# A change to a kernel

A Trainium2 kernel in raw Bass. Each change is traced through the code before it is run; then its result is given, and at the end why.

## The kernel

This version passes the check below. Parts that the changes do not touch are left out, as marked.

~~~python
from contextlib import ExitStack
import concourse.bass as bass
import numpy as np
from concourse import mybir
F32 = mybir.dt.float32
F32R = mybir.dt.float32r
BF16 = mybir.dt.bfloat16
F16 = mybir.dt.float16
I32 = mybir.dt.int32
I16 = mybir.dt.int16
U16 = mybir.dt.uint16
ALU = mybir.AluOpType
ACT = mybir.ActivationFunctionType
AX = mybir.AxisListType
RMAX = bass.bass_isa.ReduceOp.max
P = 128
B, S, D = 8, 512, 512
T = S // P
C = D // P
# ... lines 20 to 35 stand in the diff
class Held:
    def __init__(self, sem):
        self.act, self.dve, self.pool, self.sp = (sem("held_" + e) for e in ("act", "dve", "pool", "sp"))
def bank_of(what):
    if what[0].endswith("_turn") and what[0] != "f_turn":
        return "ad"[what[2] % 2]
    if what[0] == "f_turn":
        return "a"
    return "d" if what[0] == "f_mm" and what[2] == 1 else None
def holds(what):
# ... lines 46 to 101 stand in the diff
        self.bi = None if pair is None else 2 * pair + par
        self.next_par = 0 if pair is None else 1 - par
        self.next_b = 0 if pair is None else (2 * pair + 1 if par == 0 else (2 * pair + 2) % B)
    def count(self, numbers, what, each=1, more=0):
        pre, per = numbers
        if self.bi is None:
            return OFF + each * pre[what] + more
        return self.bi * (each * len(per)) + each * (len(pre) + per[what]) + more + OFF
    def unit(self, u):
# ... lines 111 to 116 stand in the diff
    w_in = [sb(f"w_in{k}", [P, C, D], F32) for k in range(4)]
    w_leftT = sb("w_leftT", [P, C, P], F32)
    loaded = sem("w_loaded")
    turned = sem("w_turned")
    done = sem("w_done")
    moved = sem("w_moved")
    def pe_program(pe):
        pe.wait_ge(loaded, 16 * 4)
        for n in range(2 * C):
# ... lines 126 to 151 left out
def phase1(nc, sb, sem, held, dram, gates, banks, ident, w_ffn):
    iota = sb("iota", [P, S], F32)
    half = sb("half", [P, 1], F32)
    b0_row = sb("b0_row", [P, S], F32)
    b1_col = sb("b1_col", [P, 1], F32)
    ffn_bias = sb("ffn_bias", [P, D], F32)
    seq_i = sb("seq_i", [P, B], I32)
    seq_f = sb("seq_f", [P, B], F32)
    nbias = sb("nbias", [P, 2, 2, S], F32)
    x = sb("x", [P, 2, T, D], F32)
    kv = sb("kv", [P, 2, 2 * D], F32)
    kT = sb("kT", [P, 2, H0, S], F32R)
    v = sb("v", [P, 2, T, 3, D], BF16)
    v_rest = sb("v_rest", [P, D], F32)
    qT = [sb("q0T", [P, 2, H0, P], F32R), sb("q1T", [P, 2, H0, P], F32R)]
    parts = {j: sb("parts_" + j, [P, H0, 3, DH0], F32R) for j in ("q", "k")}
# ... lines 168 to 179 stand in the diff
    o_sb = [sb("o_sb0", [P, D], F32), sb("o_sb1", [P, D], F32)]
    ymax = sb("ymax", [P, T], F32)
    yall = dram["yall"]
    s_bank, pT_bank, o_bank, misc = banks[0:2], banks[2:4], banks[4:6], {"a": banks[6], "d": banks[7]}
    consts_in = sem("consts_in")
    gates_ready = sem("gates_ready")
    seq_ready = sem("seq_ready")
    x_in = [sem("x_in0"), sem("x_in1")]
    kv_in = [sem("kv_in0"), sem("kv_in1")]
    mask_in = sem("mask_in")
    x_store, y_store = sem("x_store"), sem("y_store")
# ... lines 191 to 193 left out
    exp_done = sem("exp_done")
    pT_ready = sem("pT_ready")
    hi_done = sem("hi_done")
    lo_done = sem("lo_done")
    pv_done = sem("pv_done")
    filled = {"a": sem("a_filled"), "d": sem("d_filled")}
    freed = {"a": sem("a_freed"), "d": sem("d_freed")}
    stats = {j: sem("stats_" + j) for j in NORMS}
    rs_step = {j: sem("rs_step_" + j) for j in NORMS}
    normed = {j: sem("normed_" + j) for j in NORMS}
    hi_part = {j: sem("hi_part_" + j) for j in parts}
    lo_part = {j: sem("lo_part_" + j) for j in parts}
    v_step = sem("v_step")
    end_step = [sem("end_step0"), sem("end_step1")]
    x_step = [sem("x_step0"), sem("x_step1")]
    f_tanh = sem("f_tanh")
    f_step = sem("f_step")
    y_max = sem("y_max")
# ... lines 212 to 214 left out
    def x_tile(place, j, t):
        if j == "q":
            layer, t = t
            par, t = (place.par, t) if layer else tile_of_q0(place, t)
        else:
            par = place.par
        return x[:, par, t, :]
    def emptied(what, place):
        if what[0] == "f_turn":
            return xnT[:, :, :].rearrange("p c i -> p (c i)"), misc["a"][:, :]
        kind, a, g = what
        bank = misc[bank_of(what)][0:ST, :].rearrange("p (k i) -> p k i", k=4)
        if kind == "k_turn":
            return kT[0:ST, place.next_par, 4 * g:4 * g + 4, P * a:P * a + P], bank
        layer, t = a
        t = t if layer else tile_of_q0(place, t)[1]
        return qT[layer][0:ST, t % 2, 4 * g:4 * g + 4, :], bank
    def wait_turned(eng, place, j, what):
        jobs = PROLOGUE if place.bi is None else JOBS
        turns = [w for w in jobs if w[0] == j + "_turn"]
        before = [w for w in turns if jobs.index(w) < jobs.index(what)]
        if not before and place.bi is None:
            return
        for k in "ad":
            w = [w for w in (before or turns) if bank_of(w) == k][-1]
            n = place.count(BANK_NO[k], w, 1, 1)
            eng.wait_ge(filled[k], n if before else n - len(BANK_NO[k][1]))
    def pe_job(pe, place, what):
        kind, k = what[0], bank_of(what)
        if kind in ("q_turn", "k_turn"):
            j, g = kind[0], what[2]
            if g == 0:
                no, w = (KV_NO, ("kv_split", what[1])) if j == "k" else (NORM_NO[j], ("norm", j, what[1]))
                pe.wait_ge(hi_part[j], place.count(no, w, 1, 1))
                pe.wait_ge(lo_part[j], place.count(no, w, 1, 1))
            pe.wait_ge(freed[k], place.count(BANK_NO[k], what))
            for n in range(4):
                h = 4 * g + n
                src = parts[j][:, h, :, :].bitcast(F32).rearrange("p a d -> p (a d)")
                last = nc.tensor.transpose(misc[k][0:ST, P * n:P * n + P], src, ident[:, :])
            last.then_inc(filled[k], 1)
        elif kind == "f_turn":
            pe.wait_ge(normed["f"], place.count(NORM_NO["f"], ("norm", "f", what[1]), 1, 1))
            pe.wait_ge(freed["a"], place.count(BANK_NO["a"], what))
            for c in range(C):
                last = nc.tensor.transpose(misc["a"][:, P * c:P * c + P], xn["f"][:, P * c:P * c + P], ident[:, :])
            last.then_inc(filled["a"], 1)
        elif kind == "f_mm":
            if what[2] == 0:
                pe.wait_ge(freed["a"], place.count(BANK_NO["a"], ("f_turn", what[1]), 1, 1))
                pe.wait_ge(freed["d"], place.count(BANK_NO["d"], ("f_mm", what[1], 1)))
            for c in range(2 * what[2], 2 * what[2] + 2):
                last = nc.tensor.matmul(misc["d"][:, :], xnT[:, c, :], w_ffn[:, c, :], start=(c == 0), stop=(c == C - 1))
            if what[2] == 1:
                last.then_inc(filled["d"], 1)
    def pe_scores(pe, place, u):
        _, layer, t, h = UNITS[u]
        if h == 0:
            job = t if layer else t - 1
            for k, g in (("a", G - 2), ("d", G - 1)):
                if job >= 0:
                    pe.wait_ge(freed[k], place.count(BANK_NO[k], ("q_turn", (layer, job), g), 1, 1))
                else:
                    pe.wait_ge(freed[k], place.bi * len(BANK_NO[k][1]) + (len(BANK_NO[k][0]) + OFF))
            if u == 0:
                pe.wait_ge(v_step, place.bi * (4 * T) + (4 * T + OFF))
        pe.wait_ge(exp_done, place.unit(u - 2))
        stacks = [2 * h, 2 * h + 1] if layer else [h]
        for n, k in enumerate(stacks):
            last = nc.tensor.matmul(s_bank[u % 2][:, :], qT[layer][0:ST, t % 2, k, :],
                                    kT[0:ST, place.par, k, :], start=(n == 0), stop=(n == len(stacks) - 1))
        last.then_inc(s_ready, 1)
    def pe_turn(pe, place, u):
        pe.wait_ge(exp_done, place.unit(u))
        pe.wait_ge(lo_done, place.unit(u - 2))
        for c in range(T):
            last = nc.tensor.transpose(pT_bank[u % 2][:, P * c:P * c + P], p[:, u % 2, P * c:P * c + P], ident[:, :])
        last.then_inc(pT_ready, 1)
    def pe_values(pe, place, u):
        k, layer, t, h = UNITS[u]
        dh = DH1 if layer else DH0
        if h == 0:
            was = SEGMENTS[k - 2]
            pe.wait_ge(end_step[was[0]], place.nth(3 * T, 3 * was[1] + 3 - (3 * T if k < 2 else 0)))
# ... lines 299 to 305 stand in the diff
    def pe_program(pe):
        for s in (s_ready, pT_ready, pv_done, *filled.values()):
            pe.sem_inc(s, OFF)
# ... lines 309 to 333 stand in the diff
            wait_turned(act, place, "k", what)
            split_high("k", kv[:, kc % 2, 0:D])
        elif bank_of(what) == "a":
            act.wait_ge(filled["a"], place.count(BANK_NO["a"], what, 1, 1))
            if kind == "f_turn":
                act.wait_ge(filled["d"], place.count(BANK_NO["d"], ("f_mm", what[1], 1)))
            out, bank = emptied(what, place)
            nc.scalar.activation(out, bank, ACT.Copy).then_inc(freed["a"], 1)
        elif kind == "f_out":
            act.wait_ge(freed["d"], place.count(BANK_NO["d"], ("f_mm", what[1], 1), 1, 1))
            nc.scalar.activation(f_out[:, :], f_out[:, :], ACT.Tanh).then_inc(f_tanh, 1)
    def high_and_low(j):
        if j == "k":
            return parts[j][:, :, 0:2, :], parts[j][:, :, 2, :]
        return parts[j][:, :, 0:3:2, :], parts[j][:, :, 1, :]
    def split_high(j, src):
        src = src.rearrange("p (h d) -> p h d", h=H0).unsqueeze(2).broadcast_to([P, H0, 2, DH0])
        nc.scalar.activation(high_and_low(j)[0], src, ACT.Copy).then_inc(hi_part[j], 1)
    def kv_loaded(place, kc):
        n = kc // 2 + 1
        return 16 * n if place.bi is None else place.bi * 32 + 16 * (2 + n)
    def act_exp(act, place, u):
        _, layer, t, h = UNITS[u]
        act.wait_ge(max_ready, place.unit(u))
        act.wait_ge(pT_ready, place.unit(u - 2))
        if h == 0:
            act.wait_ge(end_step[layer], place.nth(3 * T, 3 * t - 3))
        nc.scalar.activation(p[:, u % 2, :], s_bank[u % 2][:, :], ACT.Exp, bias=nmax[:, u % 4:u % 4 + 1], scale=-1.0,
# ... lines 362 to 386 stand in the diff
        dve.wait_ge(exp_done, place.unit(u - 4))
        dve.sem_inc(held.dve, 1)
        out = s_bank[u % 2][:, :]
        nc.vector.tensor_tensor_reduce(out, out, nbias[:, place.par, layer, :], 1.0, BIG, ALU.add, ALU.min,
# ... lines 391 to 398 stand in the diff
        if kind == "norm":
            j, t = what[1:]
            if j == "q" and t == (0, T - 1):
                par = place.next_par
                if place.bi is None:
                    dve.wait_ge(x_in[0], 16)
                else:
                    dve.wait_ge(x_in[par], place.pair * 16 + (16 if par else 32))
            elif j == "f":
                dve.wait_ge(x_step[0], place.nth(T, t + 1))
            elif j == "q" and t[0] == 1:
                dve.wait_ge(f_step, place.nth(2 * T, 2 * t[1] + 2))
            elif j == "y":
# ... lines 412 to 418 stand in the diff
            dve.wait_ge(filled["d"], place.count(BANK_NO["d"], what, 1, 1))
            out, bank = emptied(what, place)
            nc.vector.tensor_copy(out, bank).then_inc(freed["d"], 1)
        elif kind in ("end0", "end1"):
            layer, t = int(kind[3]), what[1]
            dh, heads = (DH1, H1) if layer else (DH0, H0)
            k, u = SEGMENTS.index((layer, t)), END[layer, t] - 1
            dve.wait_ge(exp_done, place.unit(u))
            nc.vector.reciprocal(rinv[layer][:, :], rsum[layer][:, t % 2, :]).then_inc(end_step[layer], 1)
            dve.wait_ge(end_step[layer], place.nth(3 * T, 3 * t + 1))
            nc.vector.tensor_scalar(rinv[layer][:, :], rinv[layer][:, :], gates[:, layer:layer + 1], None,
                                    ALU.mult).then_inc(end_step[layer], 1)
            dve.wait_ge(end_step[layer], place.nth(3 * T, 3 * t + 2))
            dve.wait_ge(pv_done, place.unit(u))
            dve.wait_ge(x_step[layer], place.nth(T, t))
            nc.vector.tensor_tensor(o_sb[layer][:, :].rearrange("p (h d) -> p h d", h=heads),
                                    o_bank[k % 2][:, :].rearrange("p (h d) -> p h d", h=heads),
                                    rinv[layer][:, :].unsqueeze(2).broadcast_to([P, heads, dh]),
                                    ALU.mult).then_inc(end_step[layer], 1)
        elif kind == "f_mm" and what[2] == 1:
            dve.wait_ge(filled["d"], place.count(BANK_NO["d"], what, 1, 1))
            dve.wait_ge(f_step, place.nth(2 * T, 2 * what[1]))
            nc.vector.tensor_tensor(f_out[:, :], misc["d"][:, :], ffn_bias[:, :], ALU.add).then_inc(freed["d"], 1)
        elif kind == "y_out":
            t = what[1]
            dve.wait_ge(normed["y"], place.count(NORM_NO["y"], ("norm", "y", t), 1, 1))
            nc.vector.tensor_reduce(yall[:, bass.ds(place.bi * T + t, 1)], xn["y"][:, :], AX.X, ALU.max,
                                    apply_absolute_value=True).then_inc(y_max, 1)
        elif kind == "bias":
            par = place.next_par
            col = seq_f[:, 0:1] if place.bi is None else seq_f[:, bass.ds(place.next_b, 1)]
            dve.wait_ge(mask_in, 16 if place.bi is None else place.bi * 16 + 32)
            nc.vector.tensor_scalar(nbias[:, par, 0, :], iota[:, :], col, MASK0, ALU.is_ge, ALU.mult).then_inc(bias_step, 1)
            nc.vector.tensor_scalar(nbias[:, par, 1, :], mask_row(par), -MASK1, MASK1, ALU.mult, ALU.add).then_inc(bias_step, 1)
            dve.wait_ge(bias_step, place.count(BIAS_NO, what, 4, 2))
            nc.vector.tensor_tensor(nbias[:, par, 0, :], nbias[:, par, 0, :], b0_row[:, :], ALU.subtract).then_inc(bias_step, 1)
            nc.vector.tensor_scalar(nbias[:, par, 1, :], nbias[:, par, 1, :], b1_col[:, 0:1], None,
                                    ALU.subtract).then_inc(bias_step, 1)
            dve.wait_ge(bias_step, place.count(BIAS_NO, what, 4, 4))
    def dve_program(dve):
        for s in (max_ready, lo_done, freed["d"], *stats.values(), y_max, bias_step):
            dve.sem_inc(s, OFF)
        for s in end_step:
            dve.sem_inc(s, OFF)
        dve.wait_ge(consts_in, N_CONSTS)
        nc.vector.tensor_copy(seq_f[:, :], seq_i[:, :]).then_inc(seq_ready, 1)
        nc.vector.memset(half[:, :], -0.5).then_inc(seq_ready, 1)
        dve.wait_ge(seq_ready, 2)
# ... lines 467 to 482 stand in the diff
        nc.gpsimd.tensor_tensor(low, src.rearrange("p (h d) -> p h d", h=H0), high[:, :, 0, :].bitcast(F32),
# ... lines 484 to 516 stand in the diff
            split_low(pool, place, "k", KV_NO, what, kv[:, kc % 2, 0:D])
            vals, out = kv[:, kc % 2, D:2 * D], v[:, place.next_par, kc]
            if place.bi is not None:
                pool.wait_ge(pv_done, place.unit(-1))
            pool.sem_inc(held.pool, 1)
            nc.gpsimd.tensor_scalar(out[:, 0, :], vals, 1.0, 1.0, ALU.mult, ALU.mult).then_inc(v_step, 1)
            pool.wait_ge(v_step, place.count(KV_NO, what, 4, 1))
            nc.gpsimd.tensor_tensor(v_rest[:, :], vals, out[:, 0, :], ALU.subtract).then_inc(v_step, 1)
            pool.wait_ge(v_step, place.count(KV_NO, what, 4, 2))
            pool.sem_inc(held.pool, 1)
            nc.gpsimd.tensor_scalar(out[:, 1, :], v_rest[:, :], 1.0, 1.0, ALU.mult, ALU.mult).then_inc(v_step, 1)
            pool.wait_ge(v_step, place.count(KV_NO, what, 4, 3))
            nc.gpsimd.tensor_tensor(out[:, 2, :], v_rest[:, :], out[:, 1, :], ALU.subtract).then_inc(v_step, 1)
            pool.wait_ge(v_step, place.count(KV_NO, what, 4, 4))
        elif kind in ("end0", "end1"):
            layer, t = int(kind[3]), what[1]
            xt = x[:, place.par, t, :]
            pool.wait_ge(end_step[layer], place.nth(3 * T, 3 * t + 3))
            nc.gpsimd.tensor_tensor(xt, xt, o_sb[layer][:, :], ALU.add).then_inc(x_step[layer], 1)
        elif kind == "f_out":
            t = what[1]
            xt = x[:, place.par, t, :]
            pool.wait_ge(f_tanh, place.nth(T, t + 1))
            pool.sem_inc(held.pool, 1)
            nc.gpsimd.tensor_scalar(f_out[:, :], f_out[:, :], gates[:, 2:3], 1.0, ALU.mult, ALU.mult).then_inc(f_step, 1)
# ... lines 542 to 559 stand in the diff
        return ap.partition_broadcast(P)
    def sp_program(sp):
        sp.sem_inc(x_store, 16)
        sp.sem_inc(y_store, 16)
        sp.dma_start(iota[:, :], dram["iota"].partition_broadcast(P)).then_inc(consts_in, 16)
        sp.dma_start(b0_row[:, :], dram["L0_xattn_b"].partition_broadcast(P)).then_inc(consts_in, 16)
        sp.dma_start(b1_col[:, :], dram["L1_xattn_b"].partition_broadcast(P)).then_inc(consts_in, 16)
        sp.dma_start(ffn_bias[:, :], dram["L0_ffn_bias"].partition_broadcast(P)).then_inc(consts_in, 16)
        sp.dma_start(seq_i[:, :], dram["itok_Bx1_68_817"].rearrange("b o -> (b o)").partition_broadcast(P)).then_inc(consts_in, 16)
# ... lines 569 to 572 left out
        for kc in range(T):
            load_kv(sp, Place(), kc)
        with sp.Fori(0, B // 2) as pair:
            for par in (0, 1):
                place = Place(pair, par)
                sp.wait_ge(x_store, place.bi * (16 * T) + 16)
                sp.wait_ge(x_step[1], place.nth(T, 0))
                sp.dma_start(x[:, 1 - par, :, :], rows(dram["x"], place.next_b)).then_inc(x_in[1 - par], 16)
                sp.wait_ge(max_ready, place.unit(-1))
                sp.dma_start(mask_row(1 - par), dram["mask_BxS2_ik0"][place.next_b].partition_broadcast(P)).then_inc(mask_in, 16)
                for what in JOBS:
                    if what[0] == "kv_split":
                        load_kv(sp, place, what[1])
                    elif what[0] == "y_out":
                        t = what[1]
                        sp.wait_ge(x_step[1], place.nth(T, t + 1))
                        sp.dma_start(dram["x_mid"][place.bi * T + t], x[:, par, t, :]).then_inc(x_store, 16)
                        sp.wait_ge(normed["y"], place.count(NORM_NO["y"], ("norm", "y", t), 1, 1))
                        sp.dma_start(dram["y_mid"][place.bi * T + t], xn["y"][:, :]).then_inc(y_store, 16)
        sp.wait_ge(x_store, 16 * (B * T + 1))
        sp.wait_ge(y_store, 16 * (B * T + 1))
    def load_kv(sp, place, kc):
        if place.bi is not None or kc >= 2:
            what = ("kv_split", kc)
            sp.wait_ge(hi_part["k"], place.count(KV_NO, what, 1, -1))
            sp.sem_inc(held.sp, 1)
            sp.wait_ge(v_step, place.count(KV_NO, what, 4, -4))
        sp.dma_start(kv[:, kc % 2, :], dram["ctx_2048"][place.next_b, P * kc:P * kc + P, :]).then_inc(kv_in[kc % 2], 16)
    return pe_program, act_program, dve_program, pool_program, sp_program
I = 1536
N_BLK = B * S // 512
# ... lines 604 to 614 left out
class Turns:
    def __init__(self, nc, sb, sem, held, name, banks, ident):
# ... lines 617 to 620 left out
        self.scale = sb(name + "_scale", [P, 2, D // WBLK], F32)
# ... lines 622 to 632 left out
    def quantise_x(self, dve, n, half_n, k, x_inv):
        dve.wait_ge(self.loaded[k], 16 * half_n + 16)
        self.nc.vector.tensor_scalar(self.raw[:, k, :], self.raw[:, k, :], x_inv[:, 0:1], ROUND,
                                     ALU.mult, ALU.add).then_inc(self.quantised, 1)
    def quantise_w(self, dve, n, half_n, n4, k):
        size, scale, inv = self.size[:, k, :], self.scale[:, k, :], self.inv[:, k, :]
# ... lines 639 to 643 left out
        self.nc.vector.tensor_scalar(scale, size, 1.0 / WMAX, TINY, ALU.mult, ALU.max).then_inc(self.w_step, 1)
        dve.wait_ge(self.w_step, n4 + 2 + OFF)
        self.nc.vector.reciprocal(inv, scale).then_inc(self.w_step, 1)
        dve.wait_ge(self.w_step, n4 + 3 + OFF)
        blocks = self.raw[:, k, :].rearrange("p (b w) -> p b w", w=WBLK)
        self.nc.vector.tensor_tensor(blocks, blocks, inv.unsqueeze(2).broadcast_to([P, D // WBLK, WBLK]),
                                     ALU.mult).then_inc(self.w_step, 1)
# ... lines 651 to 653 left out
    def restore_x(self, pool, n, k):
# ... lines 655 to 657 left out
        self.nc.gpsimd.tensor_scalar(self.src[:, k, :], self.raw[:, k, :], -ROUND, 1.0, ALU.add,
                                     ALU.mult).then_inc(self.restored, 1)
    def restore_w(self, pool, n, k):
        pool.wait_ge(self.quantised, n + 1 + OFF)
        pool.wait_ge(self.turned, n - 1 + OFF)
        self.nc.gpsimd.tensor_tensor(self.src[:, k, :].rearrange("p (b w) -> p b w", w=WBLK),
                                     self.raw[:, k, :].rearrange("p (b w) -> p b w", w=WBLK),
                                     self.scale[:, k, :].unsqueeze(2).broadcast_to([P, D // WBLK, WBLK]),
                                     ALU.mult).then_inc(self.restored, 1)
# ... lines 667 to 673 left out
    def put_high(self, act, n, k, out):
        act.wait_ge(self.turned, n + 1 + OFF)
        act.sem_inc(self.held.act, 1)
        self.nc.scalar.activation(out, self.banks[k][:, :].rearrange("p (c i) -> p c i", i=P),
                                  ACT.Copy).then_inc(self.high, 1)
    def put_low(self, dve, n, k, out, high):
        dve.wait_ge(self.high, n + 1 + OFF)
        self.nc.vector.tensor_tensor(out, self.banks[k][:, :].rearrange("p (c i) -> p c i", i=P),
                                     high.bitcast(F32), ALU.subtract).then_inc(self.low, 1)
    def start(self, engines):
        for eng, s in (("dve", self.quantised), ("dve", self.w_step), ("dve", self.low), ("pool", self.restored),
                       ("pe", self.turned), ("act", self.high)):
            if eng in engines:
                engines[eng].sem_inc(s, OFF)
class Scales:
# ... lines 689 to 694 left out
    def mult(self, dve, out, a, b):
        self.then(dve, self.nc.vector.tensor_scalar(out[:, 0:1], a[:, 0:1], b if isinstance(b, float) else b[:, 0:1],
                                                    None, ALU.mult))
    def scale(self, dve, scale, size, unit, c):
# ... lines 699 to 702 left out
def quantised_products(nc, sb, sem, held, dram, banks, ident, sc, w_hl, name, acc_name, gate_q, weights, gates):
# ... lines 704 to 735 left out
    def sp_program(sp):
# ... lines 737 to 742 left out
        def block(blk, par):
            items = {s: rest for s, *rest in x_items(blk, 1 - par)}
# ... lines 745 to 759 left out
    def pe_program(pe):
# ... lines 761 to 769 left out
        def block(blk, par):
            items = {s: rest for s, *rest in x_items(blk, 1 - par)}
# ... lines 772 to 788 left out
    def act_program(act):
# ... lines 790 to 800 left out
        def block(blk, par):
            items = {s: rest for s, *rest in x_items(blk, 1 - par)}
            for s in range(PAIRS):
# ... lines 804 to 813 left out
                if up:
# ... lines 815 to 817 left out
                    nc.scalar.activation(gq, work[:, s % 2, :], ACT.Copy, scale=sc["gate_c"][:, 0:1]).then_inc(gate_done, 1)
                    act.wait_ge(gate_done, u + 1 + OFF)
                    act.sem_inc(held.act, 1)
                    nc.scalar.activation(work[:, s % 2, :], gq, ACT.Sigmoid, scale=sc["gate_scale"][:, 0:1]).then_inc(sigmoid_done, 1)
        each_block(act, block)
    def dve_program(dve):
# ... lines 824 to 843 left out
        def block(blk, par):
            items = {s: rest for s, *rest in x_items(blk, 1 - par)}
            for s in range(PAIRS):
# ... lines 847 to 855 left out
                if up:
                    dve.wait_ge(gate_done, u + 1 + OFF)
                    dve.wait_ge(sig_step, 2 * u + 2 + OFF)
                    nc.vector.tensor_tensor(work[:, s % 2, :], gate_q[:, bass.ds(u, 1), :].rearrange("p a i -> p (a i)"),
                                            work[:, s % 2, :], ALU.mult).then_inc(g2_done, 1)
# ... lines 861 to 877 left out
    def pool_program(pool):
# ... lines 879 to 890 left out
        def block(blk, par):
            items = {s: rest for s, *rest in x_items(blk, 1 - par)}
# ... lines 893 to 914 left out
def product_sizes(nc, sb, sem, held, dram, banks, ident, sc, w_hl, gate_q, gates):
# ... lines 916 to 939 left out
    def sp_program(sp):
# ... lines 941 to 945 left out
        def load(n, slot):
            sp.dma_start(up_f[:, slot, :].rearrange("p (u i) -> p u i", u=2),
                         dram["up"][bass.ds(2 * n, 2)].rearrange("u p i -> p u i")).then_inc(up_in[slot], 16)
# ... lines 949 to 963 left out
    def act_program(act):
# ... lines 965 to 970 left out
        def group(n, par, two):
# ... lines 972 to 974 left out
            nc.scalar.activation(work[:, par, :], gq(n), ACT.Sigmoid, scale=sc["gate_scale"][:, 0:1]).then_inc(sigmoid_done, 1)
            act.wait_ge(up_in[par], 16 * two + 16)
            act.wait_ge(stored[par], 16 * two + 16)
            nc.scalar.activation(up_q[:, par, :], up_f[:, par, :], ACT.Copy, scale=sc["up_c"][:, 0:1]).then_inc(up_quantised, 1)
            act.wait_ge(g2_done, n + 1 + OFF)
            act.sem_inc(held.act, 1)
            nc.scalar.activation(gq(n), work[:, par, :], ACT.Copy, scale=sc["g2_c"][:, 0:1]).then_inc(g2_quantised, 1)
        each_group(act, group)
    def dve_program(dve):
# ... lines 984 to 993 left out
        def group(n, par, two):
            dve.wait_ge(sig_step, 2 * n + 2 + OFF)
            nc.vector.tensor_tensor(work[:, par, :], gq(n), work[:, par, :], ALU.mult).then_inc(g2_done, 1)
            dve.wait_ge(g2_quantised, n + 1 + OFF)
            dve.wait_ge(up_quantised, n + 1 + OFF)
            nc.vector.tensor_tensor(up_f[:, par, :], gq(n), up_q[:, par, :], ALU.mult).then_inc(o_done, 1)
# ... lines 1000 to 1157 left out
def build(nc, dram):
    with ExitStack() as ctx:
# ... lines 1160 to 1163 left out
        sb = buffers(ctx)
# ... lines 1165 to 1169 left out
        banks = [ctx.enter_context(nc.psum_tensor(f"bank{k}", [P, 512], F32)) for k in range(8)]
# ... lines 1171 to 1212 left out
~~~

## The check

Each version is built for the chip and then run in the instruction-level simulator with its race detector on. The run must end, and the outputs must be finite and agree with the reference within bounds. A version can fail by a data race, a semaphore race, a deadlock, NaN or inf, wrong values, a read of memory that it has not written, or a refusal by the build. The simulator fills memory that was never written with NaN and refuses most reads of bytes that still belong to an earlier tile. The race detector takes semaphore waits and drains, with what follows from them, as order. Queue order serves between TensorE's matmuls and transposes, except in the row-tile case below; on another engine it does not order a compute instruction's write after an earlier compute instruction's read, whatever the distance. It also counts as data races, when nothing orders them, two engines on one PSUM bank and 32-partition quadrant, reads included; two matmuls from different row tiles of one tiling mode into one bank and quadrant; and two Pool instructions in which different Q7 cores both read or both write the same 16 partitions, the cores being counted from each operand's start partition. A wait on an engine's compute instruction covers its earlier compute instructions. Most reads of SBUF or PSUM bytes last written under another tensor's name are refused, padding included.

## Change 1, to the kernel above

~~~diff
--- before.py
+++ after.py
@@ -20,16 +20,16 @@
 H0, H1 = 16, 8
 DH0, DH1 = D // H0, D // H1
 G = H0 // 4
-OFF = 4
+OFF = 8
 EPS = 1e-5
 MASK0, MASK1 = 1e12, 1e30
 BIG = 3e38
-SEGMENTS = [(0, 0), (0, 1), (1, 0), (0, 2), (0, 3), (1, 1), (1, 2), (1, 3)]
+SEGMENTS = [(layer, t) for layer in (0, 1) for t in range(T)]
 UNITS = [(k, layer, t, h) for k, (layer, t) in enumerate(SEGMENTS) for h in range(H1 if layer else H0)]
 NU = len(UNITS)
 START = {seg: next(u for u, x in enumerate(UNITS) if x[0] == k) for k, seg in enumerate(SEGMENTS)}
 END = {seg: START[seg] + (H1 if seg[0] else H0) for seg in SEGMENTS}
-LAG_T, LAG_LO, LAG_PV = 1, 2, 3
+LAG_T, LAG_LO, LAG_PV = 2, 3, 4
 ST = 3 * DH0
 NORMS = ("q", "f", "y")
 Q_SCALE = (-DH0 ** -0.5, -DH1 ** -0.5)
@@ -46,56 +46,74 @@
     return "d" if what[0] == "f_mm" else bank_of(what)
 def schedule():
     at = {}
+    def free_from(slot, bank):
+        while any(holds(w) == bank for k in (-1, 0, 1) for w in at.get(slot + k, [])):
+            slot += 1
+        return slot
     def put(slot, *what):
         at.setdefault(slot, []).append(what)
+    def norm(slot, j, t):
+        put(slot, "norm", j, t)
+        put(slot + 1, "norm2", j, t)
+        put(slot + 2, "xn", j, t)
+    def queries(slot, t, turn):
+        norm(slot, "q", t)
+        put(slot + 3, "q_split", t)
+        for g in range(G):
+            turn = free_from(turn, "ad"[g % 2])
+            put(turn, "q_turn", t, g)
     for t in range(T):
         e = END[0, t] + LAG_PV
         put(e, "end0", t)
-        put(e + 1, "norm", "f", t)
-        put(e + 3, "f_turn", t)
-        put(e + 4, "f_mm", t, 0)
-        put(e + 5, "f_mm", t, 1)
-        put(e + 7, "f_out", t)
-        put(e + 8, "norm", "q", (1, t))
-        for g in range(G):
-            put(e + 10 + g // 2, "q_turn", (1, t), g)
+        norm(e + 2, "f", t)
+        put(e + 5, "f_turn", t)
+        put(e + 6, "f_mm", t, 0)
+        put(e + 7, "f_mm", t, 1)
+        put(e + 9, "f_out", t)
         e = END[1, t] + LAG_PV
         put(e, "end1", t)
-        put(e + 1, "norm", "y", t)
-        put(e + 2, "y_out", t)
-        s = (START[0, t + 1] if t + 1 < T else NU) - 8
-        put(s, "norm", "q", (0, t))
+        norm(e + 2, "y", t)
+        put(e + 6, "y_out", t)
+    for t, slot in enumerate((2, 13, 29, NU - 9)):
+        queries(slot, (0, t), slot + 5)
+    for t in range(T):
+        slot = END[0, t] + LAG_PV + (11 if t else 17)
+        queries(slot, (1, t), max(slot + 5, END[1, t - 2] - 1 if t >= 2 else 0))
+    put(30, "bias")
+    slot = 0
+    for kc in range(T):
+        slot = max(16 + 16 * kc, slot + 1)
+        put(slot, "kv_split", kc)
         for g in range(G):
-            put(s + 3 + g // 2, "q_turn", (0, t), g)
-    put(30, "bias")
-    for kc in range(T):
-        slot = 20 + 14 * kc
-        put(slot, "kv_split", kc)
-        slot += 3
-        for g in range(G):
-            slot += 1
-            while any(holds(w) == "ad"[g % 2] for w in at.get(slot, [])):
-                slot += 1
+            slot = free_from(slot + (0 if g else 6), "ad"[g % 2])
             put(slot, "k_turn", kc, g)
+    for slot, jobs in at.items():
+        for w in jobs:
+            if w[0] == "q_turn":
+                layer, t = w[1]
+                assert slot <= (START[1, t] if layer else START[0, t + 1] if t + 1 < T else NU) - 2, w
     for jobs in at.values():
         used = [holds(w) for w in jobs if holds(w)]
         assert len(used) == len(set(used)), jobs
     return at
 AT = schedule()
 JOBS = [w for s in sorted(AT) for w in AT[s]]
-STEPS = max(AT) + 2
+WRAP = max(AT) + 2 - NU
+assert all(w[0] in ("end1", "y_out") or w[1] == "y" for s, jobs in AT.items() if s >= NU - 1 for w in jobs)
 PROLOGUE = [("bias",)]
 for _kc in range(T):
     PROLOGUE += [("kv_split", _kc)] + [("k_turn", _kc, g) for g in range(G)]
-PROLOGUE += [("norm", "q", (0, T - 1))] + [("q_turn", (0, T - 1), g) for g in range(G)]
+PROLOGUE += [("norm", "q", (0, T - 1)), ("norm2", "q", (0, T - 1)), ("xn", "q", (0, T - 1)), ("q_split", (0, T - 1))] + [("q_turn", (0, T - 1), g) for g in range(G)]
 def number(want):
     return tuple({w: n for n, w in enumerate(w for w in jobs if want(w))} for jobs in (PROLOGUE, JOBS))
 BANK_NO = {k: number(lambda w: bank_of(w) == k) for k in "ad"}
 NORM_NO = {j: number(lambda w: w[:2] == ("norm", j)) for j in NORMS}
 KV_NO = number(lambda w: w[0] == "kv_split")
 BIAS_NO = number(lambda w: w[0] == "bias")
-def jobs_at(slot):
-    return [w for w in AT.get(slot - 1, []) if bank_of(w)] + [w for w in AT.get(slot, []) if not bank_of(w)]
+def emptying_at(slot):
+    return [w for w in AT.get(slot - 1, []) if bank_of(w)]
+def others_at(slot):
+    return [w for w in AT.get(slot, []) if not bank_of(w)]
 class Place:
     def __init__(self, pair=None, par=0):
         self.pair, self.par = pair, par
@@ -111,6 +129,25 @@
         return self.bi * NU + (u + 1 + OFF)
     def nth(self, per, k):
         return self.bi * per + (k + OFF)
+def run_slots(eng, slot):
+    def batch(now, after):
+        for s in range(WRAP, NU):
+            slot(s, now, None)
+        for s in range(WRAP):
+            slot(s, after, now)
+    for s in range(WRAP):
+        slot(s, Place(0, 0), None)
+    with eng.Fori(0, B // 2 - 1) as pair:
+        batch(Place(pair, 0), Place(pair, 1))
+        batch(Place(pair, 1), Place(pair + 1, 0))
+    pair = B // 2 - 1
+    batch(Place(pair, 0), Place(pair, 1))
+    batch(Place(pair, 1), None)
+def units_at(s, now, before, lag=0):
+    place, u = (now, s - lag) if s >= lag else (before, s - lag + NU)
+    return [(place, u)] if place else []
+def steps_at(s, now, before, jobs_at=lambda s: AT.get(s, [])):
+    return [(before, w) for w in jobs_at(s + NU) if before] + [(now, w) for w in jobs_at(s) if now]
 def tile_of_q0(place, t):
     return (place.par, t + 1) if t + 1 < T else (place.next_par, 0)
 def fold_weights(nc, sb, sem, dram, banks, ident, w_ffn):
@@ -168,12 +205,12 @@
     xn = {j: sb("xn_" + j, [P, D], F32) for j in NORMS}
     stat = {j: sb("stat_" + j, [P, 6], F32) for j in NORMS}
     mv = {j: sb("mv_" + j, [P, 2], F32) for j in NORMS}
-    rstd = {j: sb("rstd_" + j, [P, 3], F32) for j in NORMS}
+    rstd = {j: sb("rstd_" + j, [P, 4], F32) for j in NORMS}
     xnT = sb("xnT", [P, C, P], F32)
     f_out = sb("f_out", [P, D], F32)
     p = sb("p", [P, 2, S], F32)
-    pT_hi = sb("pT_hi", [P, 3, S], F16)
-    pT_lo = sb("pT_lo", [P, 2, S], F16)
+    pT_hi = sb("pT_hi", [P, 4, S], F16)
+    pT_lo = sb("pT_lo", [P, 3, S], F16)
     nmax = sb("nmax", [P, 4], F32)
     rsum = [sb("rsum0", [P, 2, H0], F32), sb("rsum1", [P, 2, H1], F32)]
     rinv = [sb("rinv0", [P, H0], F32), sb("rinv1", [P, H1], F32)]
@@ -299,7 +336,7 @@
         pe.wait_ge(lo_done, place.unit(u))
         terms = [(c, part, n) for c in range(T) for part, n in ((0, 0), (0, 1), (0, 2), (1, 0), (1, 1))]
         for i, (c, part, n) in enumerate(terms):
-            pT = pT_lo[:, u % 2, :] if part else pT_hi[:, u % 3, :]
+            pT = pT_lo[:, u % 3, :] if part else pT_hi[:, u % 4, :]
             last = nc.tensor.matmul(o_bank[k % 2][:, dh * h:dh * h + dh], pT[:, P * c:P * c + P],
                                     v[:, place.par, c, n, dh * h:dh * h + dh], start=(i == 0), stop=(i == len(terms) - 1))
         last.then_inc(pv_done, 1)
@@ -309,25 +346,35 @@
         pe.wait_ge(consts_in, N_CONSTS)
         for what in PROLOGUE:
             pe_job(pe, Place(), what)
-        with pe.Fori(0, B // 2) as pair:
-            for par in (0, 1):
-                place = Place(pair, par)
-                for s in range(STEPS):
-                    if s < NU:
-                        pe_scores(pe, place, s)
-                    if 0 <= s - LAG_T < NU:
-                        pe_turn(pe, place, s - LAG_T)
-                    for what in AT.get(s, []):
-                        pe_job(pe, place, what)
-                    if 0 <= s - LAG_PV < NU:
-                        pe_values(pe, place, s - LAG_PV)
+        def slot(s, now, before):
+            for place, u in units_at(s, now, before):
+                pe_scores(pe, place, u)
+            for place, u in units_at(s, now, before, LAG_PV):
+                pe_values(pe, place, u)
+            for place, u in units_at(s, now, before, LAG_T):
+                pe_turn(pe, place, u)
+            for place, what in steps_at(s, now, before):
+                pe_job(pe, place, what)
+        run_slots(pe, slot)
     def act_job(act, place, what):
         kind = what[0]
-        if kind == "norm" and what[1] in parts:
-            j = what[1]
-            act.wait_ge(normed[j], place.count(NORM_NO[j], what, 1, 1))
-            wait_turned(act, place, j, what)
-            split_high(j, xn[j][:, :])
+        if kind == "q_split":
+            act.wait_ge(normed["q"], place.count(NORM_NO["q"], ("norm", "q", what[1]), 1, 1))
+            wait_turned(act, place, "q", what)
+            split_high("q", xn["q"][:, :])
+        elif kind == "xn":
+            j, t = what[1:]
+            n, what = NORM_NO[j], ("norm", j, t)
+            if j in parts:
+                act.wait_ge(lo_part[j], place.count(n, what))
+            elif j == "f":
+                act.wait_ge(filled["a"], place.count(BANK_NO["a"], ("f_turn", (t - 1) % T), 1, 1 - (len(BANK_NO["a"][1]) if t == 0 else 0)))
+            else:
+                act.wait_ge(y_max, place.count(n, what))
+                act.wait_ge(y_store, place.bi * (16 * T) + 16 * (t + 1))
+            act.wait_ge(rs_step[j], place.count(n, what, 4, 4))
+            nc.scalar.activation(xn[j][:, :], x_tile(place, j, t), ACT.Identity, bias=rstd[j][:, 3:4],
+                                 scale=rstd[j][:, 2:3]).then_inc(normed[j], 1)
         elif kind == "kv_split":
             kc = what[1]
             act.wait_ge(kv_in[kc % 2], kv_loaded(place, kc))
@@ -362,25 +409,25 @@
                              accum_out=rsum[layer][:, t % 2, h:h + 1]).then_inc(exp_done, 1)
     def act_hi(act, place, u):
         act.wait_ge(pT_ready, place.unit(u))
-        act.wait_ge(pv_done, place.unit(u - 3))
-        nc.scalar.activation(pT_hi[:, u % 3, :], pT_bank[u % 2][:, :], ACT.Copy).then_inc(hi_done, 1)
+        act.wait_ge(pv_done, place.unit(u - 4))
+        nc.scalar.activation(pT_hi[:, u % 4, :], pT_bank[u % 2][:, :], ACT.Copy).then_inc(hi_done, 1)
     def act_program(act):
-        for s in (exp_done, hi_done, freed["a"], *hi_part.values(), f_tanh):
+        for s in (exp_done, hi_done, freed["a"], *hi_part.values(), *normed.values(), f_tanh):
             act.sem_inc(s, OFF)
         act.wait_ge(consts_in, N_CONSTS)
         nc.scalar.activation(gates[:, :], gates[:, :], ACT.Tanh).then_inc(gates_ready, 1)
         for what in PROLOGUE:
             act_job(act, Place(), what)
-        with act.Fori(0, B // 2) as pair:
-            for par in (0, 1):
-                place = Place(pair, par)
-                for s in range(STEPS):
-                    if s < NU:
-                        act_exp(act, place, s)
-                    if 0 <= s - LAG_T < NU:
-                        act_hi(act, place, s - LAG_T)
-                    for what in jobs_at(s):
-                        act_job(act, place, what)
+        def slot(s, now, before):
+            for place, u in units_at(s, now, before):
+                act_exp(act, place, u)
+            for place, u in units_at(s, now, before, LAG_T):
+                act_hi(act, place, u)
+            for place, what in steps_at(s, now, before, emptying_at):
+                act_job(act, place, what)
+            for place, what in steps_at(s, now, before, others_at):
+                act_job(act, place, what)
+        run_slots(act, slot)
     def dve_max(dve, place, u):
         _, layer, t, h = UNITS[u]
         dve.wait_ge(s_ready, place.unit(u))
@@ -391,8 +438,8 @@
                                        nmax[:, u % 4:u % 4 + 1]).then_inc(max_ready, 1)
     def dve_lo(dve, place, u):
         dve.wait_ge(hi_done, place.unit(u))
-        dve.wait_ge(pv_done, place.unit(u - 2))
-        nc.vector.tensor_tensor(pT_lo[:, u % 2, :], pT_bank[u % 2][:, :], pT_hi[:, u % 3, :],
+        dve.wait_ge(pv_done, place.unit(u - 3))
+        nc.vector.tensor_tensor(pT_lo[:, u % 3, :], pT_bank[u % 2][:, :], pT_hi[:, u % 4, :],
                                 ALU.subtract).then_inc(lo_done, 1)
     def dve_job(dve, place, what):
         kind = what[0]
@@ -412,7 +459,9 @@
                 dve.wait_ge(x_step[1], place.nth(T, t + 1))
             dve.wait_ge(normed[j], place.count(NORM_NO[j], what))
             nc.vector.bn_stats(stat[j][:, :], x_tile(place, j, t)).then_inc(stats[j], 1)
-            dve.wait_ge(stats[j], place.count(NORM_NO[j], what, 2, 1))
+        elif kind == "norm2":
+            j, t = what[1:]
+            dve.wait_ge(stats[j], place.count(NORM_NO[j], ("norm", j, t), 2, 1))
             dve.sem_inc(held.dve, 1)
             nc.vector.bn_aggr(mv[j][:, :], stat[j][:, :]).then_inc(stats[j], 1)
         elif bank_of(what) == "d" and kind != "f_mm":
@@ -467,16 +516,16 @@
         dve.wait_ge(gates_ready, 1)
         for what in PROLOGUE:
             dve_job(dve, Place(), what)
-        with dve.Fori(0, B // 2) as pair:
-            for par in (0, 1):
-                place = Place(pair, par)
-                for s in range(STEPS):
-                    if s < NU:
-                        dve_max(dve, place, s)
-                    if 0 <= s - LAG_LO < NU:
-                        dve_lo(dve, place, s - LAG_LO)
-                    for what in jobs_at(s):
-                        dve_job(dve, place, what)
+        def slot(s, now, before):
+            for place, u in units_at(s, now, before):
+                dve_max(dve, place, u)
+            for place, u in units_at(s, now, before, LAG_LO):
+                dve_lo(dve, place, u)
+            for place, what in steps_at(s, now, before, emptying_at):
+                dve_job(dve, place, what)
+            for place, what in steps_at(s, now, before, others_at):
+                dve_job(dve, place, what)
+        run_slots(dve, slot)
     def split_low(pool, place, j, numbers, what, src):
         pool.wait_ge(hi_part[j], place.count(numbers, what, 1, 1))
         high, low = high_and_low(j)
@@ -484,33 +533,25 @@
                                 ALU.subtract).then_inc(lo_part[j], 1)
     def pool_job(pool, place, what):
         kind = what[0]
-        if kind == "norm":
+        if kind == "norm2":
             j, t = what[1:]
-            n = NORM_NO[j]
+            n, what = NORM_NO[j], ("norm", j, t)
             pool.wait_ge(stats[j], place.count(n, what, 2, 2))
             pool.wait_ge(normed[j], place.count(n, what))
             pool.sem_inc(held.pool, 1)
             nc.gpsimd.tensor_scalar(rstd[j][:, 0:1], mv[j][:, 1:2], EPS, None, ALU.add).then_inc(rs_step[j], 1)
-            pool.wait_ge(rs_step[j], place.count(n, what, 3, 1))
+            pool.wait_ge(rs_step[j], place.count(n, what, 4, 1))
             nc.gpsimd.tensor_tensor(rstd[j][:, 1:2], rstd[j][:, 0:1], half[:, :], ALU.pow).then_inc(rs_step[j], 1)
-            pool.wait_ge(rs_step[j], place.count(n, what, 3, 2))
+            pool.wait_ge(rs_step[j], place.count(n, what, 4, 2))
             pool.sem_inc(held.pool, 1)
             nc.gpsimd.tensor_scalar(rstd[j][:, 2:3], rstd[j][:, 1:2], Q_SCALE[t[0]] if j == "q" else 1.0, None,
                                     ALU.mult).then_inc(rs_step[j], 1)
-            pool.wait_ge(rs_step[j], place.count(n, what, 3, 3))
-            if j in parts:
-                pool.wait_ge(lo_part[j], place.count(n, what))
-            elif j == "f":
-                pool.wait_ge(filled["a"], place.count(BANK_NO["a"], ("f_turn", (t - 1) % T), 1, 1 - (len(BANK_NO["a"][1]) if t == 0 else 0)))
-            else:
-                pool.wait_ge(y_max, place.count(n, what))
-                pool.wait_ge(y_store, place.bi * (16 * T) + 16 * (t + 1))
+            pool.wait_ge(rs_step[j], place.count(n, what, 4, 3))
             pool.sem_inc(held.pool, 1)
-            nc.gpsimd.tensor_scalar(xn[j][:, :], x_tile(place, j, t), mv[j][:, 0:1], rstd[j][:, 2:3], ALU.subtract,
-                                    ALU.mult).then_inc(normed[j], 1)
-            if j in parts:
-                pool.wait_ge(normed[j], place.count(n, what, 1, 1))
-                split_low(pool, place, j, n, what, xn[j][:, :])
+            nc.gpsimd.tensor_scalar(rstd[j][:, 3:4], mv[j][:, 0:1], rstd[j][:, 2:3], -1.0, ALU.mult,
+                                    ALU.mult).then_inc(rs_step[j], 1)
+        elif kind == "q_split":
+            split_low(pool, place, "q", NORM_NO["q"], ("norm", "q", what[1]), xn["q"][:, :])
         elif kind == "kv_split":
             kc = what[1]
             pool.wait_ge(kv_in[kc % 2], kv_loaded(place, kc))
@@ -542,18 +583,16 @@
             pool.wait_ge(f_step, place.nth(2 * T, 2 * t + 1))
             nc.gpsimd.tensor_tensor(xt, xt, f_out[:, :], ALU.add).then_inc(f_step, 1)
     def pool_program(pool):
-        for s in (*rs_step.values(), *normed.values(), *lo_part.values(), v_step, *x_step, f_step):
+        for s in (*rs_step.values(), *lo_part.values(), v_step, *x_step, f_step):
             pool.sem_inc(s, OFF)
         pool.wait_ge(seq_ready, 2)
         pool.wait_ge(gates_ready, 1)
         for what in PROLOGUE:
             pool_job(pool, Place(), what)
-        with pool.Fori(0, B // 2) as pair:
-            for par in (0, 1):
-                place = Place(pair, par)
-                for s in range(STEPS):
-                    for what in AT.get(s, []):
-                        pool_job(pool, place, what)
+        def slot(s, now, before):
+            for place, what in steps_at(s, now, before):
+                pool_job(pool, place, what)
+        run_slots(pool, slot)
     def rows(ap, b):
         return ap[b].rearrange("(t p) d -> p t d", p=P)
     def spread(ap, n):
~~~

### Trace

1. Hunks, in order.
 - `OFF` 4→8. `SEGMENTS` becomes layer 0 t=0..3, then layer 1 t=0..3. Lags become 2, 3, 4.
 - `schedule()` splits a norm into `norm`, `norm2`, `xn`, `q_split`; `free_from` spaces the banks; `WRAP` replaces `STEPS`.
 - `run_slots`, `units_at` and `steps_at` let a batch's tail overlap the next batch's head on PE, ACT, DVE and Pool. SP keeps its own loop.
 - `rstd` gets 4 columns; `pT_hi` and `pT_lo` go to 4 and 3 slots, with matching indices and `pv_done` waits.
 - The normalising write of `xn` moves from Pool to ACT, and `normed`'s initial increment moves with it. `rs_step` counts 4 per norm. Pool makes `rstd[:,3]`.

2. Geometry. Layer 0 has 4·16 units and layer 1 has 4·8, so NU=96, END[0,t]=16(t+1) and END[1,t]=72+8t. The last job is `y_out` t=3 at 96+4+6=106, so WRAP=12. Wrapped jobs are `end1` at 100, the y norm at 102 to 104, and `y_out` at 106. None uses bank a or d, as the new assert requires from slot 95 on.

3. Do the builder's asserts hold?
 - f jobs sit at 25–27, 41–43, 57–59 and 73–75.
 - Layer 0 query turns: (0,0) 7,7,9,9; (0,1) 18,18,20,20; (0,2) 34,34,36,36; (0,3) 92,92,94,94, limit 94.
 - Layer 1: (1,0) 43,45,45,47; (1,1) 52,52,54,54; (1,2) starts at max(68,71)=71 and gives 71,71,75,77, limit 78; (1,3) gives 84,84,86,86, limit 86.
 - k turns: kc=0 22,22,27,29; kc=1 38,38,47,49; kc=2 splits at 50 and turns at 59,61,61,63; kc=3 splits at 64 and turns at 77,79,79,81.
 All limits hold, and no turn enters bank d between `f_mm` 0 and 1.

4. Loop ends. The first 12 slots run with `before=None`, so `units_at` returns nothing for s<lag. The three trips of `Fori(0, B // 2 - 1)` handle batches 0..5 and the head of batch 6; the two trailing calls finish 6 and 7. In the last wrap `now=None`, so only the tail of batch 7 runs, s<lag units plus `AT[s+96]`. Each unit and job appears once per batch.

5. Softmax pipeline at slot s. PE runs scores(s), values(s-4), turn(s-2); ACT runs exp(s), hi(s-2); DVE runs max(s), lo(s-3). values(s-4) needs lo(s-4), from DVE slot s-1. turn(s-2) needs lo(s-4) too. exp(s) needs turn(s-2), which precedes PE's jobs in that slot. lo(s-3) needs hi(s-3), from ACT slot s-1. hi(u) needs values(u-4), from PE slot u. No cycle appears.

6. Could the rings be overwritten early? `pT_hi[:, u % 4, :]` is guarded by `pv_done` for u-4, and that value job itself waited `lo_done`, so the DVE read is covered. `pT_lo[:, u % 3, :]` waits for u-3. `pT_bank[u % 2]` is rewritten after `lo_done` u-2, and lo follows hi, so neither reader shares the bank with PE.

7. Segment waits. `SEGMENTS[k - 2]` for k=0 is (1,2): threshold bi·12+9-12+8, met by the previous batch's `end1` at slot 92. For k=1 it is (1,3), whose end falls in wrapped slot 4 while k=1 values start at slot 20. k=7 at slot 92 needs `end1` t=1 at 84. `rsum[t%2]` waits 3t-3, exactly through tile t-2. Is `rinv` rewritten under the previous multiply's read? DVE's `norm` f or y of tile t-1 waits `x_step`, which follows Pool's wait on the third `end_step`, and comes before the next end job. That closes it.

8. qT reuse. (0,1) fills tile 2's slot 0 from PE slot 18; tile 0's scores end at slot 15. (1,2) turns at slot 71, where `pe_scores` is issued before jobs; the emptying waits `filled`, which covers PE's earlier scores. (1,3) at 84 follows (1,1), which ends at 79. Scores wait `freed` for g=2 and g=3, issued at START-2 and emptied by START-1.

9. Norm on ACT. `bn_stats` waits all earlier `normed`; Pool's first `rstd` write does likewise. ACT waits `rs_step` 4n+4, after Pool's read of `mv` for column 3, so the next `bn_aggr` cannot overtake it. Column 3 is -mean·rstd (Q_SCALE included), so `Identity(x*scale + bias)` gives the old (x-mean)·rstd; the Trainium skill's ScalarE page gives that affine and lets scale and bias be [128,1] pointers. Pool's pointer-plus-immediate `tensor_scalar` on SBUF matches the `f_out` form. `rstd[:,3]` is written before its first read.

10. Who frees `xn`? q: `lo_part`, and Pool's low waited `hi_part`, so ACT's earlier high read is covered too. f: `filled["a"]` of the preceding f_turn; batch 0, t=0 gives 10+(20+1-28)+8=11, already passed by 8+10 after the prologue. y: `y_max` and `y_store`. The dropped Pool wait on `normed` is carried by `hi_part`, because ACT's `q_split` waits `normed` first. All `normed` increments now come from ACT, including the initial one, so no mixed-source wait arises.

11. x buffer and SP. ACT now reads `x` for y up to wrapped slot 8. SP loads that half only after its own earlier waits on `normed["y"]` for t=3 and on `x_store`, so the load is ordered after the read. ACT's first read inherits `x_in` through DVE's stats and Pool's `rs_step`. Pool's later writes to the same tile follow scores or f_turn, both after `normed`.

12. Other double buffers across batches. `kT` and `v` for next_par are written from slots 22 and 16; `v` waits `pv_done` unit(-1), whose values ran at wrapped slot 3. `nbias` is written at slot 30 after `mask_in`, and SP waited `max_ready` unit(-1) before that DMA. The u=0 `freed` wait needs only bank jobs through slot 94, emptied at 95, so it cannot block on wrapped work.

13. Cross-engine job order. norm2 goes DVE→Pool in one slot, Pool→ACT xn in the next; q_split goes ACT→Pool in one slot, with PE turns two or more later. f_mm 0 at e+6 needs ACT's emptying of f_turn, first among ACT's jobs in that slot. (1,t) norms at 37, 47, 63, 79 follow f_out at 29, 45, 61, 77. kv splits need k turns from earlier slots (50 after 49, 64 after 63). SP's y stores follow all its kv loads of the batch. No backward edge is found.

14. Space. The printed large phase-1 buffers sum to 201728 bytes; with `w_ffn` 8192 and `ident` 512 (shapes inferred from use) that is 210432. Small columns add about 700, giving roughly 211.1 KB against the skill's 208 KiB = 212992. The change adds 2 KiB plus 12 bytes. The margin is thin, and allocations on omitted lines cannot be added.

15. Weighing. Riskiest access: ACT's new write of `xn` and its late read of `x` across the batch wrap, closed by the `lo_part`/`filled`/`y_store` waits and by SP's `normed["y"]` wait. Nothing printed fails; the remaining doubt is space and the size of the reordering. The forecast is a pass.

Verdict before the run: it passes the check (chance of passing: 86 in 100).

### Result

The version passed the check.

## Why change 1 passed

A near version failed with a data race:

~~~text
RaceCondition: Single-core race (core 0)
READ(parts_k) without proper synchronization with prior op WRITE(parts_k) which is Activation instruction #183, but this READ is only synchronized with Activation instructions through #178.
Prior Instruction I-1230 : ACT Activation wait:S[d_filled]>=R[Activation_tmp_966] out=[dt.float32r@parts_k_set:[[1536, 128], [96, 16], [1, 64]]] in=[dt.float32@kv_set+1024:[[2048, 128], [32, 16], [0, 2], [1, 32]], 0, 1, 0] func=ActivationFunctionType.Copy  update:S[hi_part_k]++1
[cut]
~~~

From that version to this one:

~~~diff
--- before.py
+++ after.py
@@ -56,8 +56,8 @@
         put(slot, "norm", j, t)
         put(slot + 1, "norm2", j, t)
-        put(slot + 3, "xn", j, t)
+        put(slot + 2, "xn", j, t)
     def queries(slot, t, turn):
         norm(slot, "q", t)
-        put(slot + 4, "q_split", t)
+        put(slot + 3, "q_split", t)
         for g in range(G):
             turn = free_from(turn, "ad"[g % 2])
@@ -67,24 +67,30 @@
         put(e, "end0", t)
         norm(e + 2, "f", t)
-        put(e + 6, "f_turn", t)
-        put(e + 8, "f_mm", t, 0)
-        put(e + 9, "f_mm", t, 1)
-        put(e + 11, "f_out", t)
+        put(e + 5, "f_turn", t)
+        put(e + 6, "f_mm", t, 0)
+        put(e + 7, "f_mm", t, 1)
+        put(e + 9, "f_out", t)
         e = END[1, t] + LAG_PV
         put(e, "end1", t)
         norm(e + 2, "y", t)
         put(e + 6, "y_out", t)
-    for t, slot in enumerate((2, 12, 28, NU - 10)):
-        queries(slot, (0, t), slot + 6)
+    for t, slot in enumerate((2, 13, 29, NU - 9)):
+        queries(slot, (0, t), slot + 5)
     for t in range(T):
-        slot = END[0, t] + LAG_PV + (13 if t else 17)
-        queries(slot, (1, t), max(slot + 6, END[1, t - 2] + 1 if t >= 2 else 0))
+        slot = END[0, t] + LAG_PV + (11 if t else 17)
+        queries(slot, (1, t), max(slot + 5, END[1, t - 2] - 1 if t >= 2 else 0))
     put(30, "bias")
+    slot = 0
     for kc in range(T):
-        slot = 16 + 16 * kc
+        slot = max(16 + 16 * kc, slot + 1)
         put(slot, "kv_split", kc)
         for g in range(G):
             slot = free_from(slot + (0 if g else 6), "ad"[g % 2])
             put(slot, "k_turn", kc, g)
+    for slot, jobs in at.items():
+        for w in jobs:
+            if w[0] == "q_turn":
+                layer, t = w[1]
+                assert slot <= (START[1, t] if layer else START[0, t + 1] if t + 1 < T else NU) - 2, w
     for jobs in at.values():
         used = [holds(w) for w in jobs if holds(w)]
~~~

`parts["k"]` has a single buffer, and PE waits on `hi_part[j]` only `if g == 0`. All four `k_turn` jobs of a chunk must therefore come before the next `kv_split` in the job list. Of its own batch's turns, `wait_turned` covers only those with a smaller index in `JOBS`.

The line that keeps this is `slot = max(16 + 16 * kc, slot + 1)`. It moves chunk 2's split from slot 48 to 50, since chunk 1's last turn sits at 49. Chunk 3's split is at 64 with or without this line. There the moved f and query slots bring chunk 2's turns forward to 59, 61, 61 and 63.

The near version used `slot = 16 + 16 * kc`. Recounted by hand, `free_from` then gives chunk 2's turns slots 62, 65, 65 and 67, while chunk 3's split stays at 64. That split waits for chunk 2's first turn on bank a, but on bank d only for chunk 1's last. ACT then writes `parts_k` while three reads are still to come, and those reads wait only on `freed`.

The message fits: an ACT write of `parts_k` that waits on `d_filled` and raises `hi_part_k`, and a later READ synchronised only through #178. The part shown does not name the reading instruction, which is likely chunk 2's g=1 turn. The rule comes from the code and the message.

On a chip. No chip run of this version is shown, and a pass in the simulator leaves that open.

The trace in hindsight. The forecast was right. Step 3's slot table and step 13's "(50 after 49, 64 after 63)" reach the deciding order. Step 13 uses it only against a backward edge, and no step ties it to the reuse of `parts["k"]`.

Step 2 is false: "Wrapped jobs are `end1` at 100, the y norm at 102 to 104, and `y_out` at 106" leaves out `xn` of y tile 2 at 96 and its `y_out` at 98. Its conclusion about banks still holds.

Two slots are loose as well. Step 8's "issued at START-2" is exact only for (0,3) and (1,3), since the assert makes START-2 the latest slot and the other query turns come earlier. Step 12's slot 22 for `kT` is PE's turn into the bank, and ACT and DVE write `kT` from slot 23. Neither changes a conclusion.

Step 14's 201728 and 210432 recount correctly. It rested on inferred shapes and left-out allocations; the pass settles that the space suffices.

To carry over. When a schedule places jobs by searching for free slots, check that every reader of a single buffer still precedes its next writer in the job list, if the waits are derived from list order.
